# A change to a kernel

A Trainium2 kernel in Tile for eight cores. Each change is traced through the code before it is run; then its result is given, and at the end why.

## The inputs

From the reference program:

~~~python
kernel_name = 'mk_adj_preln_d1_adj_r2_5f6166'
_drawn_inputs = setup_float32
def setup_float32(seed: int=0):
    np.random.seed(seed)
    _w = jnp.asarray
    def _rec_inputs():
        import jax
        import jax.numpy as jnp
        _gk = jax.random.key(0)
        x = 7.22e-05 + 1 * jax.random.normal(jax.random.fold_in(_gk, 1), (64, 128, 1024), jnp.float32)
        _a = jax.random.bernoulli(jax.random.fold_in(_gk, 2), 0.03125, (128, 128))
        _a = jnp.logical_or(_a, jnp.swapaxes(_a, -1, -2))
        _a = jnp.logical_or(_a, jnp.eye(128, dtype=bool))
        _af = _a.astype(jnp.float32)
        _af = _af * jax.random.uniform(jax.random.fold_in(_gk, 3), (128, 128), jnp.float32, 0.05, 0.27663)
        adj = _af
        return (x, adj)
    x, adj = _rec_inputs()
    def _L0_gnn_setup():
        import jax, jax.numpy as jnp
        import numpy as np
        N, B, T = (1024, 16, 128)
        key = jax.random.key(0)
        k1, k2, k3, k4 = jax.random.split(key, 4)
        x = jax.random.normal(k1, (B, T, N), dtype=jnp.float32)
        weight = jax.random.normal(k2, (T, T), dtype=jnp.float32) * (1.0 / np.sqrt(T))
        bias = jax.random.normal(k3, (T,), dtype=jnp.float32) * 0.01
        u = jax.random.uniform(k4, (N * N, 2), dtype=jnp.float32, minval=1e-06, maxval=1.0 - 1e-06)
        gumbel = -jnp.log(-jnp.log(u))
        return {'x': x, 'weight': weight, 'bias': bias, 'gumbel': gumbel}
    _L0_gnn_all = _L0_gnn_setup()
    _L0_gnn_in = {k: v for k, v in _L0_gnn_all.items() if k in ('bias', 'gumbel')}
    del _L0_gnn_all
    return {'x': x, 'adj': adj, 'L0_gnn_bias': _L0_gnn_in['bias'], 'L0_gnn_gumbel': _L0_gnn_in['gumbel']}
def setup_float32(seed=0):
    import zlib
    import numpy as np
    out = dict(_drawn_inputs(seed))
    spreads = {}
    factors = {'L0_gnn_bias': 6.683, 'L0_gnn_gumbel': 5.902}
    for name, (base, spread) in spreads.items():
        noise = np.random.default_rng([zlib.crc32(name.encode()), seed]).standard_normal(out[name].shape)
        drawn = base * np.exp(spread * noise) if base else spread * noise
        out[name] = jnp.asarray(drawn.astype(out[name].dtype))
    for name, factor in factors.items():
        out[name] = (out[name] * factor).astype(out[name].dtype)
    return out
def setup_inputs():
    return {k: jnp.asarray(v).astype(jnp.bfloat16) for k, v in setup_float32(0).items()}
~~~

## The kernel

This version passes the check below.

~~~python
from concourse import mybir
import concourse.bass as bass
from concourse.libnrt import PhysicalAddress, logical_to_physical_core_id, get_dma_mask_from_physical
G = [list(range(8))]
BF = mybir.dt.bfloat16
F32 = mybir.dt.float32
U8 = mybir.dt.uint8
U16 = mybir.dt.uint16
ALU = mybir.AluOpType
ACT = mybir.ActivationFunctionType
NB = 8
def input_shard_spec():
    return {"x": (("core_a", "core_b", "hbm"), None, None)}
def peers(arm):
    rank = arm.logical % 8
    base = arm.logical - rank
    out = []
    for r in range(8):
        pa = PhysicalAddress.from_phys(logical_to_physical_core_id(base + r))
        out.append((pa.pnc, pa.rid, get_dma_mask_from_physical(arm.pa.phys, pa.phys)))
    return rank, out
def kernel(tc, ins, outs):
    nc = tc.nc
    x, wt, bias, gum = ins["x"], ins["adj"], ins["L0_gnn_bias"], ins["L0_gnn_gumbel"]
    out = outs[0]
    Pool = mybir.EngineType.Pool
    SP = mybir.EngineType.SP
    V, S, T, P = nc.vector, nc.scalar, nc.tensor, nc.gpsimd
    with tc.sbuf_pool(name="sbuf", bufs=1) as pool, tc.psum_pool(name="ps", bufs=7) as pp:
        def bank():
            return pp.tile([128, 512], F32, name="bank")
        def tl(shape, dt, name):
            return pool.tile(shape, dt, name=name)
        xs = tl([128, NB, 1024], BF, "xs")
        u = tl([128, NB, 1024], BF, "u")
        xw = tl([128, 8, NB, 128], BF, "xw")
        recv = tl([128, 7, NB, 1024], BF, "recv")
        slot = lambda i, a, b: recv[:, i, a:b, :].rearrange("p a b -> p (a b)")
        gc = slot(0, 2, 4).rearrange("p (k q j c) -> p k q j c", k=8, q=4, c=2)
        gr = slot(0, 4, 6)
        gp = slot(0, 6, 8).rearrange("p (c k d) -> p c k d", c=2, k=8)
        junk, junk2 = slot(1, 2, 3), slot(1, 4, 5)
        dg = slot(1, 3, 4).rearrange("p (b t) -> p b t", b=NB)
        nm8 = [slot(5, 2 + c, 3 + c).bitcast(U8).rearrange("p (r d k) -> p r d k", r=8, k=2) for c in range(4)]
        nmu = [slot(5, 2 + c, 3 + c).bitcast(U16) for c in range(4)]
        nmb = [slot(6, 2 + k, 3 + k) for k in range(6)] + [slot(4, 2 + k, 3 + k) for k in range(2)]
        rv = recv[:].rearrange("p r b n -> p r (b n)").rearrange("p r (q b n) -> p r q b n", q=4, b=NB)
        a2a = tl([128, 8, 128], BF, "a2a")
        hs = slot(1, 5, 6).rearrange("p (k d) -> p k d", k=8)
        xnt = tl([128, 128], BF, "xnt")
        xno = tl([128, 128], BF, "xno")
        xna = tl([128, 8, 128], BF, "xna")
        nmo = tl([128, 8, 128], BF, "nmo")
        nmo8 = tl([128, 4, 128, 2], U8, "nmo8")
        adjo = tl([128, 8, 128], BF, "adjo")
        ngd = tl([128, 8, 128], F32, "ngd")
        ngs = tl([128, 8, 128], F32, "ngs")
        qt = ngd[:].rearrange("p k d -> p (k d)").rearrange("p (a b) -> p a b", a=2)
        sqf = ngs[:].rearrange("p k d -> p (k d)")[:, 0:512].bitcast(BF).rearrange("p (k d) -> p k d", k=8)
        wsd = tl([128, 4, 8, 32], BF, "wsd")
        wa = [tl([128, 8, 8, 32], BF, f"wa{q}") for q in range(4)]
        drw = [tl([128, 8, 32], F32, f"drw{q}") for q in range(4)]
        dgt = tl([128, 4, 8, 32], BF, "dgt")
        dgq = [dgt[:, q] for q in range(4)]
        degc = tl([128, 1], F32, "degc")
        dcol1 = tl([128, 1], F32, "dcol1")
        rn0 = tl([128, 1], F32, "rn0")
        simb = slot(2, 6, 8).bitcast(F32).rearrange("p (k d) -> p k d", k=8)
        xraw = tl([128, 128], BF, "xraw")
        rcol = tl([128, 8, 1], F32, "rcol")
        dcol = tl([128, 8, 1], F32, "dcol")
        idb = tl([128, 128], BF, "idb")
        idn = tl([128, 128], BF, "idn")
        idf = tl([128, 128], F32, "idf")[:]
        onesb = tl([128, 128], BF, "onesb")
        ebig = tl([128, 128], BF, "ebig")
        wsb = tl([128, 128], BF, "wsb")
        wb = tl([128, NB, 128], BF, "wb")
        bsb = tl([128, 1], F32, "bsb")
        bsbb = tl([128, 1], BF, "bsbb")
        st = tl([128, NB, 2, 6], F32, "st")
        mv = tl([128, NB, 2], F32, "mv")
        rstd = tl([128, NB], F32, "rstd")
        asum = tl([128, NB], F32, "asum")
        nm32 = tl([128, NB], F32, "nm32")
        nmean = tl([128, NB], F32, "nmean")
        epst = tl([128, 1], F32, "epst")
        sq = slot(2, 2, 3).bitcast(F32)[:, 0:128]
        rn = tl([128, 1], F32, "rn")
        dmask = tl([128, 1], F32, "dmask")
        sqs = slot(3, 4, 5).bitcast(F32)[:, 0:128]
        fl = lambda t, a, b: t[:, a:b, :].rearrange("p k d -> p (k d)")
        pid = nc.sync.partition_id()
        pida = S.partition_id()
        pidp = P.partition_id()
        xv = x.rearrange("b t n -> t b n")
        gcp = gum.rearrange("(q k j z m) c -> q j k z (m c)", q=4, k=8, j=32, z=4)
        gvr = gum.rearrange("(i j) c -> i (j c)", j=1024)
        pieces = [(0, b, b + 1) for b in range(6)] + [(0, 6, 8)] + [(1, b, b + 2) for b in (0, 2, 4, 6)] + [(2, 0, 4), (2, 4, 8), (3, 0, 4), (3, 4, 8)]
        ONE = 7
        semi = lambda i, g: 2 * i + g if i < ONE else ONE + i
        res = u[:].rearrange("p b n -> p (b n)").rearrange("p (q b n) -> p q b n", q=4, b=NB)
        ov = out.rearrange("(r b) t n -> t r b n", r=8)
        def view(t, q, a, b):
            return t[:, q, a:b, :]
        def exchange(cc, send, get, first=(), hooks={}, base=10):
            for arm in tc.SwitchCoreId([Pool], n=128):
                rank, ps = peers(arm)
                p = ps[0]
                if rank == 0:
                    for f in first:
                        f()
                for i in (send if rank != 0 else get):
                    pc = pieces[i]
                    q, a, b = pc
                    step = min(b - a, 2)
                    if rank != 0:
                        for a0 in range(a, b, step):
                            part = (q, a0, a0 + step)
                            cc.remote_dma(view(rv[:, rank - 1], *part), view(res, *part), remote_sem=cc.sems[base + semi(i, rank // 4)], pid=p[0], routing_id=p[1], dma_engine_mask=p[2])
                        if i in hooks:
                            hooks[i]()
                    else:
                        for g, rs, inc in ((0, range(1, 4), 48), (1, range(4, 8), 32)) if i < ONE else ((0, range(1, 8), 80),):
                            cc.wait_inc(cc.sems[base + semi(i, g)], inc * ((b - a) // step), acquire=[view(rv[:, r - 1], *pc) for r in rs])
        def write(regs, eng):
            def one(r, q, a, b):
                eng.dma_start(out=ov[:, r, a:b, 256 * q:256 * q + 256], in_=view(rv[:, r - 1] if r else res, q, a, b))
            for arm in tc.Switch(regs, 8):
                if arm == 0:
                    one(0, *pieces[0])
                    one(0, *pieces[1])
                    for i, (q, a, b) in enumerate(pieces):
                        if i > 1:
                            one(0, q, a, b)
                        for r, e in ((1, 4), (4, 8)):
                            for a0 in range(a, b):
                                eng.dma_start(out=ov[:, r:e, a0, 256 * q:256 * q + 256], in_=rv[:, r - 1:e - 1, q, a0, :])
        def evac(q, a, n, ps):
            pin = ps[:, 0:256 * n].rearrange("p (b n) -> p b n", b=n)
            xo = xs[:, a:a + n, 256 * q:256 * q + 256]
            tt = qt[:, (a // 2) % 2, 256 * (a % 2):256 * (a % 2) + 256 * n].rearrange("p (b n) -> p b n", b=n)
            for i in range(n):
                V.tensor_tensor(out=tt[:, i, :].rearrange("p (r j) -> p r j", r=8), in0=pin[:, i, :].rearrange("p (r j) -> p r j", r=8), in1=drw[q][:], op=ALU.mult)
            pin = tt
            V.scalar_tensor_tensor(out=res[:, q, a:a + n, :], in0=pin, scalar=bsb[:, 0:1], in1=xo, op0=ALU.add, op1=ALU.add)
        def main(q, a, n):
            ps = bank()
            for i in range(n):
                for k in range(8):
                    T.matmul(ps[:, 256 * i:256 * i + 256], lhsT=xw[:, k, a + i, :], rhs=wa[q][:, :, k, :], start=i == 0 and k == 0, stop=i == n - 1 and k == 7, skip_group_check=True)
            return ps
        wps = pp.tile([128, 512], F32, name="warm", bufs=1)
        def warm(n):
            for i in range(n):
                T.matmul(wps[:], lhsT=idb[:], rhs=xs[:, 0, 0:512], start=True, stop=True)
        with tc.manual_schedule(), tc.collective(replica_groups=G, shared_outs=[recv[:], a2a[:], xna[:], dcol[:], rcol[:]] + [w[:] for w in wa], sems=10 + ONE + len(pieces)) as cc:
            def bcast(dst, src, i, pat="R p f -> S p R f", **kw):
                return cc.remote_dma_broadcast_einops(dst, src, remote_sem=cc.sems[i], **(kw or dict(repeat=pat)))
            for b in range(NB):
                nc.sync.dma_start(out=xs[:, b, :], in_=xv[:, b, :])
                if b == 1:
                    nc.sync.dma_start(out=wsb[:], in_=wt[:, :])
            for q in range(4):
                nc.sync.dma_start(out=gr[32 * q:32 * q + 32, :], in_=gvr[bass.ds(pid * 32 + q * 256, 32), :])
            for q2 in range(4):
                for q in range(4):
                    nc.sync.dma_start(out=gc[32 * q2:32 * q2 + 32, :, q, :, :].rearrange("p k j c -> p k (j c)"), in_=gcp[q2][:, :, q, bass.ds(pid * 64, 64)])
            nc.sync.dma_start(out=bsbb[:], in_=bias.rearrange("(t o) -> t o", o=1))
            def diag(t, v, base):
                P.memset(t, base)
                P.affine_select(out=t, in_=t, compare_op=ALU.not_equal, fill=v, base=0, pattern=[[-1, 128]], channel_multiplier=1)
            diag(idb[:], 1.0, 0.0)
            diag(idn[:], -1.0, 0.0)
            diag(idf, 1.0, 0.0)
            diag(ebig[:], 1e30, 0.0)
            P.memset(onesb[:], 1.0)
            V.memset(epst[:], 1e-5)
            S.activation(out=rstd[:, 0:1], in_=epst[:], func=ACT.Sqrt)
            hps = [(bank(), 0, 512), (bank(), 512, 256), (bank(), 768, 256)]
            col = lambda t, b: t[:, b:b + 1]
            mean = {}
            def dve_sum(b):
                V.tensor_scalar(out=junk2, in0=xs[:, b, :], scalar1=1.0, scalar2=0.0, op0=ALU.mult, op1=ALU.add, accum_out=col(asum, b))
                V.tensor_scalar(out=col(nm32, b), in0=col(asum, b), scalar1=-1.0 / 32768, scalar2=None, op0=ALU.mult)
                V.tensor_scalar(out=col(nmean, b), in0=col(asum, b), scalar1=-1.0 / 1024, scalar2=None, op0=ALU.mult)
                mean[b] = (col(nmean, b), ALU.add)
            def act_sum(b):
                S.activation(out=junk, in_=xs[:, b, :], func=ACT.Identity, accum_out=col(asum, b))
                P.tensor_scalar(out=col(nm32, b), in0=col(asum, b), scalar1=-1.0 / 32768, scalar2=None, op0=ALU.mult)
                P.tensor_scalar(out=col(nmean, b), in0=col(asum, b), scalar1=-1.0 / 1024, scalar2=None, op0=ALU.mult)
                mean[b] = (col(nmean, b), ALU.add)
            def act_sq(b):
                S.activation(out=junk, in_=xs[:, b, :], func=ACT.Square, scale=1.0 / 32, bias=col(nm32, b), accum_out=mv[:, b, 1:2])
            def bns(b, h):
                V.bn_stats(out=st[:, b, h, :], in_=xs[:, b, 512 * h:512 * h + 512])
            def agg(b):
                V.bn_aggr(out=mv[:, b, :], in_=st[:, b, :, :])
                mean[b] = (mv[:, b, 0:1], ALU.subtract)
            def act_std(a, b):
                S.activation(out=rstd[:, a:b], in_=mv[:, a:b, 1], func=ACT.Sqrt, bias=epst[:])
            def mku(b):
                m, op0 = mean[b]
                V.tensor_scalar(out=u[:, b, :].rearrange("p (r q j) -> p r q j", r=8, q=4), in0=xs[:, b, :].rearrange("p (q r j) -> p r q j", q=4, r=8),
                                scalar1=m, scalar2=0.0, op0=op0, op1=ALU.max)
            def rec(a, b):
                V.reciprocal(out=rstd[:, a:b], in_=rstd[:, a:b])
            def mkdg(b, e):
                e.tensor_scalar(out=dg[:, b, :], in0=idb[:], scalar1=col(rstd, b), scalar2=None, op0=ALU.mult)
            def mkwb(b, e):
                e.tensor_scalar(out=wb[:, b, :], in0=wsb[:], scalar1=col(rstd, b), scalar2=None, op0=ALU.mult)
            def hmm(*bs):
                for hp, o, n in hps:
                    for b in bs:
                        T.matmul(hp[:, 0:n], lhsT=dg[:, b, :], rhs=u[:, b, o:o + n], start=b == 0, stop=b == NB - 1)
            xwps = {}
            def xwmm(b, h):
                ps = xwps.get((b, h)) or bank()
                xwps[b, h] = ps
                for i in range(4):
                    k = 4 * h + i
                    T.matmul(ps[:, 128 * i:128 * i + 128], lhsT=u[:, b, 128 * k:128 * k + 128], rhs=wb[:, b, :], start=i == 0, stop=i == 3)
            def xwev(b, h):
                S.copy(xw[:, 4 * h:4 * h + 4, b, :], xwps[b, h][:].rearrange("p (k o) -> p k o", k=4))
            grv = gr.rearrange("p (q r j c) -> p c q r j", q=4, r=8, c=2)
            def gcopy(c, q):
                P.tensor_copy(gp[:, c, :, 32 * q:32 * q + 32], grv[:, c, q, :, :])
            dve_sum(0)
            act_sq(0)
            bns(1, 0)
            mku(0)
            bns(1, 1)
            agg(1)
            act_sum(2)
            act_std(0, 2)
            act_sum(4)
            act_sq(2)
            bns(3, 0)
            mku(1)
            bns(3, 1)
            rec(0, 2)
            mkdg(0, P)
            mkdg(1, P)
            mkwb(0, P)
            agg(3)
            mku(2)
            act_std(2, 4)
            act_sum(6)
            act_sq(4)
            bns(5, 0)
            mku(3)
            bns(5, 1)
            rec(2, 4)
            mkdg(2, P)
            mkdg(3, P)
            gcopy(0, 0)
            agg(5)
            mku(4)
            act_std(4, 6)
            act_sq(6)
            bns(7, 0)
            mku(5)
            bns(7, 1)
            rec(4, 6)
            agg(7)
            mkdg(4, V)
            mkdg(5, P)
            for q in range(1, 4):
                gcopy(0, q)
            mku(6)
            act_std(6, 8)
            mku(7)
            rec(6, 8)
            mkdg(6, V)
            mkdg(7, V)
            hmm(0)
            hmm(1)
            xwmm(0, 0)
            xwmm(0, 1)
            hmm(2)
            hmm(3)
            hmm(4)
            hmm(5)
            hmm(6, 7)
            for q in range(4):
                S.copy(gp[:, 1, :, 32 * q:32 * q + 32], grv[:, 1, q, :, :])
            P.tensor_tensor(out=gp[:, 1, bass.ds(pidp, 1), :], in0=gp[:, 1, bass.ds(pidp, 1), :], in1=ebig[:].unsqueeze(1), op=ALU.subtract)
            mkwb(1, P)
            gps = [bank(), bank()]
            def gmm(h, a, b):
                for i in range(a, b):
                    o = gps[h][:, 128 * i:128 * i + 128]
                    T.matmul(o, lhsT=gp[:, 1, 4 * h + i, :], rhs=idb[:], start=i == 0, stop=False, skip_group_check=True)
                    T.matmul(o, lhsT=gp[:, 0, 4 * h + i, :], rhs=idn[:], start=False, stop=i == 3, skip_group_check=True)
            def gmin(a, b):
                V.tensor_tensor(out=fl(ngs, a, b), in0=gps[a // 4][:, 128 * (a % 4):128 * (a % 4) + 128 * (b - a)], in1=fl(ngd, a, b), op=ALU.min)
            gmm(0, 0, 4)
            gmm(1, 0, 4)
            xwmm(1, 0)
            V.tensor_copy(fl(hs, 0, 4), hps[0][0][:])
            S.copy(fl(hs, 4, 6), hps[1][0][:, 0:256])
            S.copy(fl(hs, 6, 8), hps[2][0][:, 0:256])
            inc = bcast(a2a[:], hs, 0, rearrange="R p S f -> S p R f")
            cc.wait_inc(cc.sems[0], inc, acquire=[a2a[:]])
            for b in range(2, 8):
                mkwb(b, V)
            for a in (0, 4):
                V.tensor_tensor(out=ngd[:, a:a + 4, :].rearrange("p k (q j) -> p k q j", q=4), in0=gc[:, a:a + 4, :, :, 1], in1=gc[:, a:a + 4, :, :, 0], op=ALU.subtract)
            gmin(0, 2)
            xwev(0, 0)
            xwev(0, 1)
            xwev(1, 0)
            sp = bank()
            for r in range(8):
                T.matmul(sp[:, 0:128], lhsT=a2a[:, r, :], rhs=idb[:], start=r == 0, stop=r == 7)
            raw = bank()
            for r in range(8):
                T.matmul(raw[:, 0:128], lhsT=idb[:], rhs=a2a[:, r, :], start=r == 0, stop=r == 7)
            S.activation(out=sq, in_=sp[:, 0:128], func=ACT.Square, accum_out=rn[:])
            S.activation(out=rn0[:], in_=rn[:], func=ACT.Sqrt)
            S.copy(xraw[:], raw[:, 0:128])
            inc = bcast(xna[:], xraw[:], 1)
            V.tensor_scalar(out=rn[:], in0=rn0[:], scalar1=6.4e-11, scalar2=None, op0=ALU.max)
            V.reciprocal(out=rn[:], in_=rn[:])
            V.tensor_scalar(out=xnt[:], in0=sp[:, 0:128], scalar1=rn[:], scalar2=None, op0=ALU.mult)
            gmin(2, 4)
            incr = bcast(rcol[:], rn[:], 1)
            npz = bank()
            T.matmul(npz[:, 0:128], lhsT=xnt[:], rhs=idb[:], start=True, stop=True)
            S.copy(xno[:], npz[:, 0:128])
            gmin(4, 8)
            cc.wait_inc(cc.sems[1], inc + incr, acquire=[xna[:], rcol[:]])
            xwmm(1, 1)
            xwev(1, 1)
            T.matmul(wps[:, 0:256], lhsT=idb[:], rhs=xs[:, 0, 0:256], start=True, stop=True)
            xwps[2, 0] = bank()
            sims = [bank(), bank(), bank()]
            grp = {k: (sims[0], k) if k < 1 else (sims[1], k - 1) if k < 4 else (sims[2], k - 4) for k in range(8)}
            simk = lambda k: grp[k][0][:, 128 * grp[k][1]:128 * grp[k][1] + 128]
            for k in range(8):
                T.matmul(simk(k), lhsT=xna[:, k, :], rhs=xno[:], start=k in (0, 1, 4), stop=k in (0, 3, 7))
            for c in range(4):
                for k in (2 * c, 2 * c + 1):
                    V.scalar_tensor_tensor(out=nmo8[:, c, :, k % 2], in0=simk(k), scalar=rcol[:, k, :], in1=ngs[:, k, :], op0=ALU.mult, op1=ALU.is_gt)
                inc = bcast(nm8[c].rearrange("p r d k -> p r (d k)"), nmo8[:, c].rearrange("p d k -> p (d k)"), 2 + c)
                P.tensor_copy(nmo[:, 2 * c:2 * c + 2, :], nmo8[:, c].rearrange("p d k -> p k d"))
                for k in ((0,), (1, 2, 3), (), (4, 5, 6, 7))[c]:
                    S.activation(out=simb[:, k, :], in_=simk(k), func=ACT.Copy, scale=rcol[:, k, :])
                if c < 3:
                    bh = ((2, 0), (2, 1), (3, 0))[c]
                    xwmm(*bh)
                    if c < 2:
                        xwev(*bh)
                    else:
                        warm(1)
            for c in range(4):
                cc.wait_inc(cc.sems[2 + c], inc, acquire=[nm8[c]])
            def mkadj(a, b):
                V.tensor_tensor(out=fl(adjo, a, b), in0=fl(simb, a, b), in1=fl(ngd, a, b), op=ALU.is_gt)
            def vlo(c):
                V.tensor_scalar(out=nmb[2 * c].bitcast(U16), in0=nmu[c], scalar1=1, scalar2=14, op0=ALU.bitwise_and, op1=ALU.logical_shift_left)
            def vhi(c):
                V.tensor_scalar(out=nmb[2 * c + 1].bitcast(U16), in0=nmu[c], scalar1=6, scalar2=0x4000, op0=ALU.logical_shift_left, op1=ALU.bitwise_and)
            def shi(c):
                S.activation(out=nmb[2 * c + 1].rearrange("p (r d) -> p r d", r=8), in_=nm8[c][:, :, :, 1], func=ACT.Copy, scale=2.0)
            for h in range(2):
                V.tensor_scalar(out=nmb[0].bitcast(U16)[:, 512 * h:512 * h + 512], in0=nmu[0][:, 512 * h:512 * h + 512], scalar1=1, scalar2=14, op0=ALU.bitwise_and, op1=ALU.logical_shift_left)
            for h in range(2):
                V.tensor_scalar(out=nmb[1].bitcast(U16)[:, 512 * h:512 * h + 512], in0=nmu[0][:, 512 * h:512 * h + 512], scalar1=6, scalar2=0x4000, op0=ALU.logical_shift_left, op1=ALU.bitwise_and)
            vlo(1)
            vhi(1)
            vlo(2)
            vhi(2)
            vlo(3)
            vhi(3)
            mkadj(0, 4)
            mkadj(4, 8)
            xwev(3, 0)
            cps = [bank(), bank()]
            for k, m in [(k, m) for k in range(4) for m in range(8)] + [(k, m) for g in (4, 6) for h in range(2) for k in (g, g + 1) for m in range(4 * h, 4 * h + 4)]:
                T.matmul(cps[m // 4][:, 128 * (m % 4):128 * (m % 4) + 128], lhsT=nmb[k][:, 128 * m:128 * m + 128], rhs=nmo[:, k, :],
                         start=k == 0 and m % 4 == 0, stop=k == 7 and m % 4 == 3, skip_group_check=True)
            def ps4(h, a, b):
                return cps[h][:].rearrange("p (m d) -> p m d", m=4)[:, :, a:b]
            wv = lambda q, n, k: wsd[:, q:q + n, k:k + 4, :].rearrange("p q k j -> p k q j")
            dv = lambda t, a, b: t[:, :, a:b].rearrange("p k (q j) -> p k q j", j=32)
            def wsq(h, q, n):
                a, b = 32 * q, 32 * (q + n)
                S.activation(out=sqf[:, 4 * h:4 * h + 4, a:b], in_=ps4(h, a, b), func=ACT.Square)
            def wmul(h, q, n):
                a, b = 32 * q, 32 * (q + n)
                V.tensor_tensor(out=wv(q, n, 4 * h), in0=dv(sqf[:, 4 * h:4 * h + 4], a, b), in1=dv(adjo[:, 4 * h:4 * h + 4], a, b), op=ALU.mult)
            def wsend(q, a=0, b=8):
                return bcast(wa[q][:, :, a:b, :].rearrange("p r k j -> p r (k j)"), wsd[:, q, a:b, :].rearrange("p k j -> p (k j)"), 7 + min(q, 2))
            wsq(0, 0, 1)
            wsq(0, 1, 3)
            wsq(1, 0, 1)
            wsq(1, 1, 3)
            wmul(0, 0, 1)
            wmul(1, 0, 1)
            incq = wsend(0)
            wmul(0, 1, 3)
            wmul(1, 1, 3)
            for b, h in ((3, 1), (4, 0), (4, 1), (5, 0)):
                xwmm(b, h)
            xwev(3, 1)
            xwev(4, 0)
            dre = bank()
            for h in range(2):
                for q in range(4):
                    for k in range(4 * h, 4 * h + 4):
                        T.matmul(dre[32 * q:32 * q + 32, 0:1], lhsT=wsd[:, q, k, :], rhs=onesb[:, 0:1], start=k == 0, stop=k == 7, skip_group_check=True, tile_position=(0, 32 * q))
            V.tensor_scalar(out=degc[:], in0=dre[:, 0:1], scalar1=4.0, scalar2=None, op0=ALU.max)
            V.tensor_scalar(out=dmask[:], in0=dre[:, 0:1], scalar1=6.0, scalar2=None, op0=ALU.is_gt)
            V.reciprocal(out=degc[:], in_=degc[:])
            S.activation(out=dcol1[:], in_=degc[:], func=ACT.Sqrt, scale=dmask[:])
            inc = bcast(dcol[:], dcol1[:], 6)
            wsend(1)
            wsend(2, 0, 6)
            xwev(4, 1)
            xwmm(5, 1)
            xwmm(6, 0)
            xwmm(6, 1)
            V.tensor_copy(bsb[:], bsbb[:])
            cc.wait_inc(cc.sems[6], inc, acquire=[dcol[:]])
            for q in range(4):
                P.tensor_tensor(out=dgq[q], in0=idf[:, 32 * q:32 * q + 32].unsqueeze(1).broadcast_to([128, 8, 32]), in1=dcol[:].broadcast_to([128, 8, 32]), op=ALU.mult)
            def drow(q):
                ps = bank()
                T.matmul(ps[:, 0:256], lhsT=onesb[:], rhs=dgq[q].rearrange("p k j -> p (k j)"), start=True, stop=True)
                S.copy(drw[q][:].rearrange("p k j -> p (k j)"), ps[:, 0:256])
            cc.wait_inc(cc.sems[7], incq, acquire=[wa[0][:]])
            cc.wait_inc(cc.sems[8], incq, acquire=[wa[1][:]])
            def wscale(q, ks, e):
                for k in ks:
                    if e is S:
                        S.activation(out=wa[q][:, :, k, :], in_=wa[q][:, :, k, :], func=ACT.Copy, scale=dcol[:, k, :])
                    else:
                        V.tensor_scalar(out=wa[q][:, :, k, :], in0=wa[q][:, :, k, :], scalar1=dcol[:, k, :], scalar2=None, op0=ALU.mult)
            wscale(0, (0, 1, 2, 4, 5, 6), V)
            wscale(0, (3, 7), S)
            pb = [bank(), bank()]
            def mm0(b, ks):
                for k in ks:
                    T.matmul(pb[b][:, 0:256], lhsT=xw[:, k, b, :], rhs=wa[0][:, :, k, :], start=k == 0, stop=k == (6, 7)[b], skip_group_check=True)
            mm0(0, (0, 3, 1))
            drow(0)
            mm0(0, (2, 7, 4, 5, 6))
            mm0(1, range(8))
            xwev(5, 0)
            xwev(5, 1)
            xwev(6, 0)
            xwev(6, 1)
            evac(0, 0, 1, pb[0])
            evac(0, 1, 1, pb[1])
            wscale(1, range(4), S)
            evac(0, 2, 1, main(0, 2, 1))
            evac(0, 3, 1, main(0, 3, 1))
            wscale(1, range(4, 6), V)
            for b in (4, 5):
                evac(0, b, 1, main(0, b, 1))
            xwmm(7, 0)
            xwmm(7, 1)
            xwev(7, 0)
            xwev(7, 1)
            wscale(1, range(6, 8), V)
            for b in (6, 7):
                evac(0, b, 1, main(0, b, 1))
            for q in range(1, 4):
                drow(q)
            w3 = lambda: (wsend(2, 6, 8), wsend(3))
            exchange(cc, range(7), (), (w3,), {6: w3})
            exchange(cc, (), range(7))
            cc.wait_inc(cc.sems[9], 3 * incq, acquire=[wa[2][:], wa[3][:]])
            for q in range(1, 4):
                for a in range(0, 8, 2):
                    evac(q, a, 2, main(q, a, 2))
                    if q < 3 and a < 4:
                        wscale(q + 1, range(2 * a, 2 * a + 4), V)
            exchange(cc, range(7, len(pieces)), range(7, len(pieces)))
        with tc.manual_schedule():
            write({SP: pid}, nc.sync)
~~~

## The check

Each version is built for the chip and then run in the instruction-level simulator with its race detector on. The run must end, and the outputs must be finite and agree with the reference within bounds. A version can fail by a data race, a semaphore race, a deadlock, NaN or inf, wrong values, a read of memory that it has not written, or a refusal by the build. The simulator fills memory that was never written with NaN and refuses most reads of bytes that still belong to an earlier tile. Tile gives a tile its slot at its first write; tiles of one tag take their slots in the order in which the code first writes them, while other ready work may be reordered; a deadlock over slots is found when the kernel is built.

## Change 1, to the kernel above

~~~diff
--- before.py
+++ after.py
@@ -96,8 +96,8 @@
         xv = x.rearrange("b t n -> t b n")
         gcp = gum.rearrange("(q k j z m) c -> q j k z (m c)", q=4, k=8, j=32, z=4)
         gvr = gum.rearrange("(i j) c -> i (j c)", j=1024)
-        pieces = [(0, b, b + 1) for b in range(6)] + [(0, 6, 8)] + [(1, b, b + 2) for b in (0, 2, 4, 6)] + [(2, 0, 4), (2, 4, 8), (3, 0, 4), (3, 4, 8)]
-        ONE = 7
+        pieces = [(0, b, b + 1) for b in range(4)] + [(0, 4, 5), (0, 5, 6), (0, 6, 8)] + [(1, b, b + 2) for b in (0, 2, 4, 6)] + [(2, 0, 2), (2, 2, 4), (2, 4, 8), (3, 0, 4), (3, 4, 8)]
+        ONE = 11
         semi = lambda i, g: 2 * i + g if i < ONE else ONE + i
         res = u[:].rearrange("p b n -> p (b n)").rearrange("p (q b n) -> p q b n", q=4, b=NB)
         ov = out.rearrange("(r b) t n -> t r b n", r=8)
@@ -470,7 +470,7 @@
                 drow(q)
             w3 = lambda: (wsend(2, 6, 8), wsend(3))
             exchange(cc, range(7), (), (w3,), {6: w3})
-            exchange(cc, (), range(7))
+            exchange(cc, (), range(6))
             cc.wait_inc(cc.sems[9], 3 * incq, acquire=[wa[2][:], wa[3][:]])
             for q in range(1, 4):
                 for a in range(0, 8, 2):
~~~

### Trace

1. Hunk one: `pieces` writes the q=0 entries differently, and splits `(2, 0, 4)` into `(2, 0, 2), (2, 2, 4)`. `ONE` goes from 7 to 11. These touch `semi`, the `sems=` count, and the send, get and output loops over `res` and `rv`. Hunk two: the second `exchange` call's `get` goes from `range(7)` to `range(6)`, touching `cc.sems` waits and `recv` acquires on core 0.

2. The list by hand: indices 0..3 are (0,0,1)..(0,3,4), 4 is (0,4,5), 5 is (0,5,6), 6 is (0,6,8). Indices 7..10 are q=1 pairs; 11 (2,0,2), 12 (2,2,4), 13 (2,4,8), 14 (3,0,4), 15 (3,4,8). That is 16 pieces, was 15. The first seven are the same as before, and every b of every q is covered once.

3. Do semaphore indices collide? For i < 11, `2 * i + g` gives 0..21; for i = 11..15, `ONE + i` gives 22..26. With `base=10` the range is 10..36. `sems=10 + ONE + len(pieces)` is 10+11+16 = 37, so the last index is 36. The broadcasts use 0..9. No index is shared, and 37 is well below the 256 that the Trainium skill's overview gives per core.

4. Do the counts agree? Before, a piece at or past ONE waited for 80 per part from seven senders; a piece below it waited 48 from ranks 1..3 and 32 from ranks 4..7, whose sum is 80. So near senders contribute 16 each and far ones 8 each. Piece 7 now sends one part (b-a = 2, step 2), to sem 10+14 from ranks 1..3 and 10+15 from ranks 4..7, and the waits are 48 and 32. Piece 10 uses 30 and 31 likewise. Pieces 11 and 12 have one part each, wait 80. Piece 13 has two parts, wait 160, as do 14 and 15. All agree.

5. Are the new sends sourced from written bytes? Piece 11 reads `res[:, 2, 0:2]`, written by `evac(2, 0, 2, ...)`; piece 12 reads what `evac(2, 2, 2, ...)` writes. Both evacuations come before the last `exchange`. No new operand shape appears: a [128, 2, 256] part was already the size sent for the larger pieces.

6. Which pieces are sent and which waited? Sent: `range(7)` in the first call, whose `i in hooks` still meets 6, then `range(7, 16)`. Waited by core 0: `()` in the first call, `range(6)` in the second, `range(7, 16)` in the third. The sent set is 0..15; the waited set is 0..5 and 7..15. Piece 6, `(0, 6, 8)`, is sent by seven cores on sems 22 and 23, and core 0 never waits for either.

7. Is piece 6 read on core 0? `write` runs arm 0 over all pieces with i > 1. For i = 6, a0 = 6 and 7, it issues `in_=rv[:, r - 1:e - 1, q, a0, :]` for (1,4) and (4,8). Those are elements 1536..2047 of every `recv` rank slot, exactly where the remote DMAs of piece 6 write.

8. Does another wait cover it? The acquires name `view(rv[:, r - 1], *pc)` for other pieces only; piece 5 ends at element 1536 and piece 7 begins at 2048. The local `slot(...)` aliases begin at row 2, element 2048, so no local dependency covers these bytes either.

9. Could the waits for later pieces order it by the hardware? The DMA page of the Trainium skill says that a semaphore increment is strongly ordered after earlier writes of that same SDMA engine, but that completion is not FIFO per issuing engine, and that the full count of a DMA's own semaphore is the ordering an author has. No printed wait on core 0 is on piece 6's count, so the SP read and the seven remote writes have no declared order. The bytes would probably have arrived in time, so values need not be wrong; the missing edge remains on every schedule.

10. The renumbering holds. The dropped index 6 leaves remote writes into `recv` unordered with the output DMAs on core 0. The increments on sems 22 and 23 are unwaited too. The forecast is a data race reported on those `recv` bytes.

Verdict before the run: it fails with a data race (chance of passing: 4 in 100).

### Result

The version failed with a data race.

~~~text
concourse.bass_interp.WorkerRaceCondition: Worker process crashed during simulation: 1 (exit code 1)
Worker 1 raised bass_rust.RaceCondition: Multi-core race on recv_103: prior op issued by core 1, current op issued by core 0 (detected on core 0)
READ(recv_103) without proper synchronization with prior op WRITE(recv_103) that updates collective_22_88 to 16, but this READ only waited on collective_22_88 >= 0. The current op is SDMA packets on HWDGE queue of SP (qSPDynamicHW) engines 0,1,2,3,4,5,6,7,8,9,10,11,12,13,14,15 (#49 on engine 0).
Prior Instruction I-795 :  PL RemoteDMAHostgenTriggerAnt wait:S[DVE_88]>=100 out=[dt.bfloat16@recv_103_set+1536:[[57344, 128], [1, 512]]] in=[dt.bfloat16@u_101_set+1536:[[8192, 128], [1, 512]]] local_sem_update=SyncUpdate(sync_type='semaphore', id=152, ant_name='DMAHOSTGEN2_88', update_mode='sem-add-imm', update_value=16, update_reg=None) dma_engine_masks=[65535] alu_ops=[0] n_srcs=[1] n_dsts=[1] dst_core_ids=[4] dst_routing_ids=[0] dst_write_sems=[123] dst_write_sem_names=['collective_22_88'] src_core_ids=[256] src_read_sems=[256] src_read_sem_names=['']  layer=timed_kernel
Current Instruction I-3817 :  SP DMACopy wait:S[DMAHW1_88]>=96 out=[dt.bfloat16@out_set+1835008:[[1024, 128], [1048576, 3], [1, 256]]] in=[dt.bfloat16@recv_103_set+1536:[[57344, 128], [8192, 3], [1, 256]]] queue=qSPDynamicHW mode=Copy oob_is_err=True cce_op=AluOpType.bypass single_packet=False ant_dge_precooked=True  update:S[DMAHW1_88]+=16 layer=timed_kernel
Prior Instruction Traceback:
File "kernel.py", line 472, in kernel
exchange(cc, range(7), (), (w3,), {6: w3})
File "kernel.py", line 120, in exchange
cc.remote_dma(view(rv[:, rank - 1], *part), view(res, *part), remote_sem=cc.sems[base + semi(i, rank // 4)], pid=p[0], routing_id=p[1], dma_engine_mask=p[2])
~~~

## Trying a fix

Steps 6 to 10 found this fault. `collective_22_88` is the sem of piece 6, `(0, 6, 8)`, for ranks 1 to 3: base 10 plus 2 * 6. Instruction I-795 of core 1 writes at element 1536; core 0's I-3817 reads there having waited only for >= 0. `range(6)` is the faulty line. The wait for piece 6, on sems 22 and 23, has to return.

~~~diff
--- before.py
+++ after.py
@@ -471,5 +471,5 @@
             w3 = lambda: (wsend(2, 6, 8), wsend(3))
             exchange(cc, range(7), (), (w3,), {6: w3})
-            exchange(cc, (), range(6))
+            exchange(cc, (), range(7))
             cc.wait_inc(cc.sems[9], 3 * incq, acquire=[wa[2][:], wa[3][:]])
             for q in range(1, 4):
~~~

With `range(7)` core 0 declares 48 on sem 22 and 32 on sem 23, with acquires over elements 1536 to 2047 of all seven rank slots, so the output DMAs of piece 6 wait for them. The sent and waited sets are then both 0 to 15. The new `pieces` and `ONE = 11` stay; semaphores end at index 36 of 37 and the counts were recounted in steps 3 and 4. The remaining risk is a limit on semaphores that 37 might exceed. Chance of passing: 90 in 100.

The patched version passed the check.

The run confirms that `range(7)` in the second call, with the re-split `pieces` and `ONE = 11` kept, passes in the simulator; the patched version was not run on a chip. The patch cures the fault: the wait it restores is for bytes that `write` reads. It gives up no part of the change but the shortened range. The forecast's worry about 37 semaphores did not come true.

## Why change 1 failed

The rule on `cc.wait_inc` decides the case: by default it executes nothing and makes this core's later accesses of its `acquire=` buffers wait for the count. Before the change, the second call's `range(7)` matched the first call's sends. With `range(6)` core 0 announces no count for piece 6, so neither its read of those bytes nor the end of the kernel waits for that count. On a chip a read that came too early would send stale bytes to `out`.

The trace in hindsight. Steps 6 and 7 decided it, and step 8 rightly excluded cover by other acquires. One remark in step 7 is false and one in step 9 is unsupported, though the verdict rests on neither. Step 7 says that arm 0 runs over the pieces with i > 1, but `if i > 1:` guards only `one(0, q, a, b)`, and the received slots are read for every piece. Step 9's guess that the bytes would probably have arrived in time has no support: in `write` the read of piece 6 follows the reads of pieces 0 to 5, and no printed line holds it until q = 1 to 3 are done. The pass of the patched version bears out steps 3 to 5 in the simulator: the renumbering and the split of `(2, 0, 4)` are sound there. Step 4's shares of 16 and 8 per part rest on the code's 48 and 32; the message confirms the 16 for core 1 only.

To carry over. When a list of transfers is re-split and its index ranges are edited, compare the set of indices sent with the set announced by `wait_inc` before the received buffer is read, over all calls together.
